# A change to a kernel

A Trainium2 kernel in raw Bass. Each change is traced through the code before it is run; then its result is given, and at the end why.

## The inputs

From the reference program:

~~~python
kernel_name = 'mk_vit_tower_d1_tok_img2048_r4_cd74d9'
~~~

The reference program's inputs, by name, type and shape:

~~~text
x: float32 [16, 256, 64, 2]
L0_tok_log_dt: float32 [256]
L0_tok_B_ri: float32 [256, 64, 2]
L0_tok_inv_A_real: float32 [256, 64]
L0_tok_A_imag: float32 [256, 64]
L0_attn_w_qkv: float32 [512, 1536]
L0_attn_b_qkv: float32 [1536]
L0_attn_pool_q: float32 [4, 512]
L0_attn_w_lm_qkv: float32 [512, 1536]
L0_attn_b_lm_qkv: float32 [1536]
L0_attn_w_lm_out: float32 [512, 512]
L0_attn_b_lm_out: float32 [512]
L0_attn_w_l2t_q: float32 [512, 512]
L0_attn_b_l2t_q: float32 [512]
L0_attn_w_l2t_out: float32 [512, 512]
L0_attn_b_l2t_out: float32 [512]
L0_attn_w_lm_kv: float32 [512, 1024]
L0_attn_b_lm_kv: float32 [1024]
L0_attn_w_out: float32 [512, 512]
L0_attn_b_out: float32 [512]
L0_attn_w_gate: float32 [512, 32]
L0_attn_b_gate: float32 [32]
L0_ffn_w_gate: float32 [2048, 512]
L0_ffn_w_up: float32 [2048, 512]
L0_ffn_w_down: float32 [512, 2048]
~~~

## The kernel

This version passes the check below. Parts that the changes do not touch are left out, as marked.

~~~python
import math
from contextlib import ExitStack, contextmanager
import concourse.bass as bass
import numpy as np
from concourse import mybir
ALU = mybir.AluOpType
ACT = mybir.ActivationFunctionType
AX = mybir.AxisListType
F32 = mybir.dt.float32
BF16 = mybir.dt.bfloat16
FP8 = mybir.dt.float8e4
U32 = mybir.dt.uint32
P = 128
BATCH = 16
TOK = 256
D = 512
NST = 64
H = 32
DH = 16
M = 4
S = 64
# ... lines 22 to 24 left out
I = 2048
KC = D // P
QB = 32
EPS_LN = 1e-5
EPS_SM = 1e-9
SCALE = DH ** -0.5
# ... lines 31 to 68 left out
class Steps:
    def __init__(self, eng, sem, per=0, turn=None):
        self.eng, self.sem, self.per, self.turn, self.n = eng, sem, per, turn, 0
    def mark(self, ins):
        ins.then_inc(self.sem, 1)
        self.n += 1
        return self.n
# ... lines 76 to 79 left out
    def end(self):
        assert self.n == self.per, f"steps per turn: {self.n}"
class PerTile:
    def __init__(self, sem, per=1):
        self.sem, self.per = sem, per
    def credit(self, eng):
        eng.sem_inc(self.sem, 2 * self.per)
    def upto(self, t, j=None):
        return t * self.per + (2 * self.per + (self.per if j is None else j))
    def done(self, t, back):
        return t * self.per + (3 - back) * self.per
def tokenizer(nc, A, consts_d, h_d):
# ... lines 92 to 94 left out
    with ctx:
        def sb(name, shape, dt=F32):
            return ctx.enter_context(nc.sbuf_tensor(name, shape, dt))
        def sem(name):
            return nc.alloc_semaphore(name)
# ... lines 100 to 107 left out
        par = sb("tk_par", [P, 4, TOK])
# ... lines 109 to 118 left out
        ps = [ctx.enter_context(nc.psum_tensor(f"tk_ps{i}", [P, 512], F32)) for i in range(8)]
# ... lines 120 to 122 left out
        def c(name):
            a, b = CAT[name]
            return cst[:, a:b]
        ident = c("ident")
# ... lines 127 to 374 left out
def three_parts(nc, dve, st, row, parts, tmp):
    st(dve.tensor_copy(parts[0:1, 0], row))
    st(dve.tensor_tensor(tmp, row, parts[0:1, 0], ALU.subtract))
    st(dve.tensor_copy(parts[0:1, 1], tmp))
    st(dve.tensor_tensor(tmp, tmp, parts[0:1, 1], ALU.subtract))
    st(dve.tensor_copy(parts[0:1, 2], tmp))
class PoolAttention:
    def __init__(self, nc, ctx, name):
        def sb(n, shape, dt=F32):
            return ctx.enter_context(nc.sbuf_tensor(f"{name}_{n}", shape, dt))
        def count(n, per=1):
            return PerTile(nc.alloc_semaphore(f"{name}_{n}"), per)
# ... lines 387 to 390 left out
        self.pT = sb("pT", [P, 2, P])
# ... lines 392 to 423 left out
    def tensor_transpose(self, pe, t, bank, ident):
        pe.wait_ge(self.prob.sem, self.prob.upto(t))
        pe.transpose(bank[:, P:2 * P], self.pa[:].rearrange("p b s -> p (b s)"), ident).then_inc(self.ptp.sem, 1)
    def scalar_copy(self, act, t, bank):
        act.wait_ge(self.ptp.sem, self.ptp.upto(t))
        act.wait_ge(self.sums.sem, self.sums.done(t, 1))
# ... lines 430 to 438 left out
    def vector_pick(self, dve, t, bank, headm, out):
        dve.wait_ge(self.sums.sem, self.sums.upto(t))
        dve.wait_ge(self.lm.sem, self.lm.done(t, 1))
        dve.tensor_tensor(self.lmx[:].rearrange("p c b h m -> p (c b) h m"),
                          bank[:, 0:256].rearrange("p (c h m) -> p c h m", c=8, h=8),
                          headm[:, None, :, None].to_broadcast([P, 8, 8, M]), ALU.mult).then_inc(self.read.sem, 1)
# ... lines 445 to 448 left out
def attention_local(nc, A, K, h_s, q_s, k_s, v_s, o_s):
    ctx = ExitStack()
    with ctx:
        def sb(name, shape, dt=F32):
            return ctx.enter_context(nc.sbuf_tensor("al_" + name, shape, dt))
        def sem(name):
            return nc.alloc_semaphore("al_" + name)
        def count(name, per=1):
            return PerTile(sem(name), per)
        c = K.c
        ident = c("ident")
# ... lines 460 to 468 stand in the diff
        caus = sb("caus", [P, 8, S], BF16)
        hx = sb("hx", [P, 2, D])
        bn = sb("bn", [P, 2, 6])
        mv = sb("mv", [P, 2, 2])
# ... lines 473 to 477 left out
        xT = sb("xT", [P, 2, KC, P])
        r1 = sb("r1", [P, 2 * H, DH])
        r2 = sb("r2", [P, 2 * H, DH])
        qk = sb("qk", [P, 2 * D])
        tg = sb("tg", [P, H])
        omg = sb("omg", [P, 2, H])
        v = sb("v", [P, 2, D])
        vbd = sb("vbd", [P, 2, 2, 4, KC, 2, DH + 1])
        qT = sb("qT", [P, 2, KC, P])
        kT = sb("kT", [P, 2, KC, P])
# ... lines 488 to 504 stand in the diff
        st_r, xn_r, xt_p, xT_r, vg_a, vg_b, vs_r, v_r, tg_r = (count(n) for n in (
            "stc", "xnc", "xtp", "xTc", "vga", "vgb", "vsc", "vc", "tgc"))
        k_p, q_p, kr_r, qr_r, ks_r, qs_r = (count(n) for n in ("kp", "qp", "ropek", "ropeq", "ksum", "qsum"))
        qT_p, qT_r, kT_p, kT_r, kbd_r, pv_p, o_r = (count(n) for n in (
            "qTp", "qTc", "kTp", "kTc", "kbdc", "pvp", "oc"))
        s_p = count("sp", 4)
        mx_r = count("mxc")
        sub_r = count("sub", 2)
# ... lines 513 to 518 stand in the diff
        s_dset = sem("s_dset")
        s_tick = sem("s_tick")
        wq_in, wx_r, wv_r, we_r = count("wq_in", 48), count("wx"), count("wv"), count("we")
        wq_r, wt_p, wt_r = count("wq", 3), count("wtp", 3), count("wtr", 3)
        s_pw = sem("s_pw")
        att = PoolAttention(nc, ctx, "ap")
        def weight_sources(n):
            wg_, wu_, wd_ = A["L0_ffn_w_gate"], A["L0_ffn_w_up"], A["L0_ffn_w_down"]
            m = n % BATCH
            return (wg_[bass.ds(m * P, P), :], wu_[bass.ds(m * P, P), :],
                    wd_[bass.ds((m % 4) * P, P), bass.ds((m // 4) * D, D)])
# ... lines 530 to 574 stand in the diff
                    sp.wait_ge(v_r.sem, v_r.upto(t))
                    sp.dma_start(row(v_s), v[:, T]).then_inc(v_out[T].sem, 16)
                    sp.wait_ge(kT_r.sem, kT_r.upto(t))
# ... lines 578 to 584 stand in the diff
                            sp.wait_ge(xn_r.sem, xn_r.upto(i * 2 + 4 + U))
# ... lines 586 to 596 stand in the diff
            pool.memset(att.pT[:], 0.0).then_inc(att.zeroed, 1)
            ks_r.credit(pool)
            qs_r.credit(pool)
            def rope_sums(t):
                for part, ready, free, out in ((1, kr_r, kT_p, ks_r), (0, qr_r, qT_p, qs_r)):
                    pool.wait_ge(ready.sem, ready.upto(t))
                    pool.wait_ge(free.sem, free.done(t, 1))
                    heads = slice(part * H, (part + 1) * H)
                    pool.tensor_tensor(qk[:, part * D:(part + 1) * D].rearrange("p (h d) -> p h d", d=DH), r1[:, heads],
                                       r2[:, heads], ALU.add).then_inc(out.sem, 1)
            def scaled(n):
                pool.wait_ge(wx_r.sem, wx_r.upto(n))
                for u in range(3):
                    ins = pool.tensor_tensor(blocks(qv[:, u]), blocks(qwt[:, u]), spread(qinv[:, 16 * u:16 * u + 16]),
                                             ALU.mult)
                ins.then_inc(wv_r.sem, 1)
            def rounded(n, units, ls):
                pool.wait_ge(we_r.sem, we_r.upto(n))
                for u in units:
# ... lines 616 to 639 stand in the diff
            act.wait_ge(att.zeroed, 1)
            def turned(t, T):
                act.wait_ge(xt_p.sem, xt_p.upto(t))
                act.activation(xT[:, T].rearrange("p c t -> p (c t)"), ps[:, 6], ACT.Copy).then_inc(xT_r.sem, 1)
            def normalised(t, T):
                act.wait_ge(xt_p.sem, xt_p.done(t, 2))
                act.activation(xn[:, T], hx[:, T], ACT.Identity, bias=nmr[:, T:T + 1], scale=y1[:, T:T + 1]
                               ).then_inc(xn_r.sem, 1)
            def values(t, i, T):
                act.wait_ge(vg_a.sem, vg_a.upto(t))
                act.wait_ge(v_out[T].sem, v_out[T].done(i, 1))
                act.activation(v[:, T, 0:half], ps[:, 2, 0:half], ACT.Copy)
                act.wait_ge(qr_r.sem, qr_r.done(t, 1))
                act.activation(tg[:], ps[:, 2, half:half + H], ACT.Tanh, scale=0.5).then_inc(tg_r.sem, 1)
                act.wait_ge(vg_b.sem, vg_b.upto(t))
                act.activation(v[:, T, half:], ps[:, 3, 0:half], ACT.Copy).then_inc(vs_r.sem, 1)
            def paired_values(t, T):
                act.wait_ge(vs_r.sem, vs_r.upto(t))
                vx = v[:, T].rearrange("p (c g r d) -> p g c r d", c=KC, g=4, r=2)
                for b in range(2):
                    for r in range(2):
                        ins = act.activation(vbd[r * S:(r + 1) * S, T, b, :, :, r, 0:DH],
                                             vx[b * S:(b + 1) * S, :, :, r], ACT.Copy)
# ... lines 663 to 670 stand in the diff
                    normalised(n * 2 + T, T)
                if n == 0:
                    turned(0, 0)
# ... lines 674 to 682 stand in the diff
                    act.wait_ge(s_p.sem, s_p.done(t, 1))
                    for r in range(2):
                        ins = act.activation(kbd[:, :, :, r].rearrange("p c b s -> p (c b) s"),
                                             ps[:, 5].rearrange("p (c s) -> p c s", s=S), ACT.Copy,
                                             scale=kpar[:, r:r + 1])
# ... lines 688 to 700 stand in the diff
                    for g in range(2):
                        act.wait_ge(sub_r.sem, sub_r.upto(t, g + 1))
                        act.activation(p[:, g], p[:, g], ACT.Exp).then_inc(exp_r.sem, 1)
                    act.wait_ge(mx_r.sem, mx_r.upto(t))
                    act.wait_ge(pt_p.sem, pt_p.done(t, 1))
                    for g in (2, 3):
                        for hd in range(8):
                            ins = act.activation(p[:, g, hd * S:(hd + 1) * S], ps[:, g, hd * S:(hd + 1) * S], ACT.Exp,
                                                 bias=mx[:, 8 * g + hd:8 * g + hd + 1])
                        ins.then_inc(exp_r.sem, 1)
                    att.scalar_copy(act, t, ps[:, 7])
                    for g in range(4):
# ... lines 713 to 735 stand in the diff
            def statistics(n, ls):
                dve.wait_ge(xn_r.sem, xn_r.done(n * 2 + 1, 2))
                for T in range(2):
                    dve.wait_ge(hx_in[T].sem, hx_in[T].upto(n))
                    ls.mark(dve.bn_stats(bn[:, T], hx[:, T]))
                ls.wait(ls.n)
                dve.sem_inc(s_tick, 1)
                ls.mark(dve.bn_aggr(mv[:, 0], bn[:, 0]))
                ls(dve.bn_aggr(mv[:, 1], bn[:, 1]))
                rsqrt_steps(dve, ls, mv[:, :, 1], ve[:], y1[:], y2[:])
                dve.scalar_tensor_tensor(nmr[:], mv[:, :, 0], -1.0, y1[:], ALU.mult, ALU.mult).then_inc(st_r.sem, 1)
            def rope(t, T, part):
                proj, ready, free = ((q_p, qr_r, qs_r), (k_p, kr_r, ks_r))[part]
                dve.wait_ge(proj.sem, proj.upto(t))
                dve.wait_ge(free.sem, free.done(t, 1))
# ... lines 751 to 759 left out
            def gates(t, i, T):
                dve.wait_ge(tg_r.sem, tg_r.upto(t))
                dve.wait_ge(o_out[T].sem, o_out[T].done(i, 1))
                dve.tensor_scalar(omg[:, T], tg[:], -0.5, 0.5, ALU.mult, ALU.add)
                dve.tensor_scalar(o[:, T, D:], tg[:], 0.5, 0.5, ALU.mult, ALU.add)
            def exponents(n, ls):
                dve.wait_ge(wq_in.sem, wq_in.upto(n))
                dve.wait_ge(wq_r.sem, wq_r.done(n, 1))
                block_exponents(dve, ls, qwt[:].rearrange("p u (k s) -> p (u k) s", s=QB), qeb[:], qinv[:], qback[:],
                                2, -2)
                ls.wait(ls.n)
                dve.sem_inc(wx_r.sem, 1)
            def binades(n, ls):
                dve.wait_ge(wv_r.sem, wv_r.upto(n))
                ls(dve.tensor_scalar(qe[:].bitcast(U32), qv[:].bitcast(U32), EXP_MASK, None, ALU.bitwise_and))
                ls.mark(dve.tensor_scalar(qe[:], qe[:], 1.0, ROUND / 2, ALU.max, ALU.mult))
                ls(dve.tensor_scalar(qv[:], qv[:], 6.0, -6.0, ALU.min, ALU.max))
                dve.sem_inc(we_r.sem, 1)
# ... lines 778 to 795 stand in the diff
                    dve.tensor_reduce(mx[:], ps[:, 0:4].rearrange("p b (h s) -> p (b h) s", s=S), AX.X, ALU.max,
                                      negate=True).then_inc(mx_r.sem, 1)
                    dve.wait_ge(mx_r.sem, mx_r.upto(t))
                    dve.wait_ge(pt_p.sem, pt_p.done(t, 1))
                    for g in range(2):
                        dve.tensor_tensor(p[:, g].rearrange("p (h s) -> p h s", s=S),
                                          ps[:, g].rearrange("p (h s) -> p h s", s=S),
# ... lines 803 to 813 stand in the diff
                    pv = ps[:, 0:2, 0:272].rearrange("p b (k r d) -> p b k r d", k=8, r=2)
                    for b in range(2):
                        ls.mark(dve.reciprocal(rden[:, 16 * b:16 * b + 16].rearrange("p (k r) -> p k r", r=2),
                                               pv[:, b, :, :, DH]))
# ... lines 818 to 821 left out
                    for g in range(4):
                        k0 = 4 * (g % 2)
                        ins = dve.tensor_tensor(
                            o[:, T, 0:D].rearrange("p (c g r d) -> p g c r d", c=KC, g=4, r=2)[:, g],
                            pv[:, g // 2, k0:k0 + 4, :, 0:DH],
# ... lines 827 to 879 stand in the diff
                        ins = pe.matmul(ps[32 * k:32 * k + 32, 7, 0:P], pqs[:, k].rearrange("p h m -> p (h m)"),
                                        kT[:, T, k], start=True, stop=True)
                    ins.then_inc(att.scores.sem, 1)
                    pe.wait_ge(qT_r.sem, qT_r.upto(t))
                    if T == 1:
# ... lines 885 to 891 stand in the diff
                    pe.wait_ge(kbd_r.sem, kbd_r.upto(t))
                    for k in range(KC):
                        for b in range(2):
                            for g in range(4):
                                rows = slice(32 * g, 32 * g + 32)
                                ins = pe.matmul(ps[b * S:(b + 1) * S, g, k * P:(k + 1) * P],
                                                qT[rows, T, k, b * S:(b + 1) * S],
                                                kbd[rows, k, b].rearrange("p r s -> p (r s)"),
# ... lines 900 to 918 stand in the diff
                        if g != 1:
                            pe.wait_ge(pt_a.sem, pt_a.upto(t, max(g + 1, 2)))
                        for k in range(KC):
                            for b in range(2):
                                kk = 4 * (g % 2) + k
                                ins = pe.matmul(ps[b * S:(b + 1) * S, g // 2, 34 * kk:34 * kk + 34],
                                                pT[:, g, k * P + b * S:k * P + (b + 1) * S],
# ... lines 926 to 931 stand in the diff
        def sb(name, shape, dt=F32):
            return ctx.enter_context(nc.sbuf_tensor("la_" + name, shape, dt))
        def sem(name):
            return nc.alloc_semaphore("la_" + name)
        c = K.c
        ident = c("ident")
# ... lines 938 to 940 left out
        kpar = sb("kpar", [P, 2])
# ... lines 942 to 946 left out
        pT = sb("pT", [P, 2, 4, 512])
# ... lines 948 to 951 left out
        ps = ctx.enter_context(nc.psum_tensor("la_ps", [P, 8, 512], F32))
        s_w, s_w2 = sem("w_in"), sem("w2_in")
        s_set, s_qk_p, s_qk, s_kbd, s_v_p, s_v = (sem(n) for n in ("set", "qkp", "qkc", "kbdc", "vp", "vc"))
# ... lines 955 to 959 left out
        def _(sp):
            sp.dma_start(w[:], A["L0_attn_w_lm_qkv"].rearrange("(c p) n -> p c n", p=P)).then_inc(s_w, 16)
            sp.dma_start(bqk[:], A["L0_attn_b_lm_qkv"][0:2 * D].rearrange("(c p) -> p c", p=P)).then_inc(s_w, 16)
            sp.dma_start(bv[:], A["L0_attn_b_lm_qkv"][2 * D:].partition_broadcast(P)).then_inc(s_w, 16)
            sp.dma_start(wo[:], A["L0_attn_w_lm_out"].rearrange("(c p) n -> p c n", p=P)).then_inc(s_w2, 16)
            sp.dma_start(bo[:], A["L0_attn_b_lm_out"].rearrange("(c p) -> p c", p=P)).then_inc(s_w2, 16)
            sp.dma_start(wq[:], A["L0_attn_w_l2t_q"].rearrange("(c p) n -> p c n", p=P)).then_inc(s_w2, 16)
            sp.dma_start(bq[:], A["L0_attn_b_l2t_q"].rearrange("(c p) -> p c", p=P)).then_inc(s_w2, 16)
        @block.scalar
        def _(act):
            act.wait_ge(s_w, 48)
# ... lines 971 to 986 left out
            dve.tensor_scalar(kpar[:], c("par"), SCALE, None, ALU.mult).then_inc(s_set, 1)
# ... lines 988 to 1035 left out
        def _(pe):
# ... lines 1037 to 1051 left out
            def scores(n):
# ... lines 1053 to 1058 left out
                for j in range(2):
                    for g in range(4):
                        rows = slice(32 * g, 32 * g + 32)
                        cc = 2 * hf + j
                        ins = pe.matmul(ps[:, 4 * u + g, j * 256:(j + 1) * 256], qkT[rows, cc, R * P:(R + 1) * P],
                                        kbd[rows, cc, R].rearrange("p r k -> p (r k)"), start=False, stop=True,
                                        skip_group_check=True)
# ... lines 1066 to 1103 left out
def landmarks_from_tokens(nc, K, k_s, v_s):
    ctx = ExitStack()
    with ctx:
        def sb(name, shape, dt=F32):
            return ctx.enter_context(nc.sbuf_tensor("lt_" + name, shape, dt))
        def sem(name):
            return nc.alloc_semaphore("lt_" + name)
# ... lines 1111 to 1116 left out
        pT = sb("pT", [P, 2, 2, 2, P])
        lmx = sb("lmx", [P, KC * Y, M, 8])
        ps = ctx.enter_context(nc.psum_tensor("lt_ps", [P, 6, 512], F32))
# ... lines 1120 to 1141 left out
        def _(act):
            act.wait_ge(s_zero, 1)
            def exp(i):
# ... lines 1145 to 1148 left out
                for y in range(Y):
                    ins = act.activation(pa[:, u, y], scores_b(u)[:, y * S:(y + 1) * S], ACT.Exp,
                                         bias=nmax[:, u, y:y + 1], accum_out=tot[:, u, y:y + 1])
# ... lines 1152 to 1257 left out
def landmark_keys(nc, A, K, gv_s):
    ctx = ExitStack()
    with ctx:
        def sb(name, shape, dt=F32):
            return ctx.enter_context(nc.sbuf_tensor("lk_" + name, shape, dt))
        def sem(name):
            return nc.alloc_semaphore("lk_" + name)
# ... lines 1265 to 1267 left out
        ps = ctx.enter_context(nc.psum_tensor("lk_ps", [P, 8, 512], F32))
        s_w, s_op, s_lm, s_kp, s_vp, s_v, s_out = (sem(n) for n in ("w", "op", "lm", "kp", "vp", "v", "out"))
# ... lines 1270 to 1316 left out
    st(eng.tensor_reduce(ebits.bitcast(F32), x, AX.X, ALU.max, apply_absolute_value=True))
# ... lines 1318 to 1330 left out
def attention_global(nc, A, K, h_s, q_s, o_s, gv_s, h1_s):
    ctx = ExitStack()
    with ctx:
        def sb(name, shape, dt=F32):
            return ctx.enter_context(nc.sbuf_tensor("ag_" + name, shape, dt))
        def sem(name):
            return nc.alloc_semaphore("ag_" + name)
        c = K.c
        ident = c("ident")
        w = sb("w", [P, KC, D])
        b_row, b_tmp = sb("b_row", [1, D]), sb("b_tmp", [1, D])
        b_parts, b3, ones3 = sb("b_parts", [1, 3, D], BF16), sb("b3", [3, D], BF16), sb("ones3", [3, P], BF16)
# ... lines 1343 to 1348 left out
        p, pT = sb("p", [P, 2, D]), sb("pT", [P, 2, KC, P])
# ... lines 1350 to 1357 left out
        ps = ctx.enter_context(nc.psum_tensor("ag_ps", [P, 7, 512], F32))
        psx = ctx.enter_context(nc.psum_tensor("ag_psx", [P, 8, P], BF16))
        s_w, s_wl, s_b3, s_set, s_d = (sem(n) for n in ("w_in", "wl", "b3s", "set", "d"))
        q_in, o_in, h_in, g_in, gv_in, h1_out = (sem(n) for n in ("q_in", "o_in", "h_in", "g_in", "gv_in", "h1_out"))
        gbk_r, gbd_r, s_p, sub_r, exp_r, sg_r, pt_p, pt_r, pv_p, a2_r, a_r, at_p, at_r = (sem(n) for n in (
            "gbk", "gbd", "s", "sub", "exp", "sgr", "ptp", "ptr", "pv", "a2_r", "a_r", "atp", "atr"))
        op_p, h1_t, nm_r, xn_r, ex_r, xv_r, xq_r, xt_p, xt_r = (sem(n) for n in (
# ... lines 1365 to 1372 left out
        def _(sp):
# ... lines 1374 to 1379 left out
            def values(i):
                if i:
                    sp.wait_ge(gbd_r, i)
                for r in range(8):
                    sp.dma_start(gvr[r * NL:(r + 1) * NL], gv_s[i * NL:(i + 1) * NL]).then_inc(gv_in, 16)
            def gates(i):
                if i:
                    sp.wait_ge(sg_r, i)
                sp.dma_start(gate[:], rows_of(o_s, i)[:, :, D:]).then_inc(g_in, 16)
# ... lines 1389 to 1439 left out
        def _(act):
# ... lines 1441 to 1447 left out
            def values(i):
                act.wait_ge(gv_in, 128 * (i + 1))
                if i:
                    act.wait_ge(pv_p, i)
                rows = gvr[:].rearrange("p (c h d) -> p c h d", c=KC, h=8)
                for n in range(8):
                    ins = act.activation(gvbd[:, :, n], rows[:, :, n], ACT.Copy, scale=c("headm")[:, n:n + 1])
                ins.then_inc(gbd_r, 1)
# ... lines 1456 to 1499 left out
        def _(dve):
# ... lines 1501 to 1509 left out
            blocks = lambda x: x.rearrange("p b (k s) -> p (b k) s", s=QB)
# ... lines 1511 to 1547 left out
            def statistics(i):
                ls.wait(ls.n)
                ls.mark(dve.bn_aggr(mv[:, 0], bn[:, 0]))
                ls(dve.bn_aggr(mv[:, 1], bn[:, 1]))
                rsqrt_steps(dve, ls, mv[:, :, 1], ve[:], y[:], t1[:])
                dve.scalar_tensor_tensor(nmr[:], mv[:, :, 0], -1.0, y[:], ALU.mult, ALU.mult).then_inc(nm_r, 1)
# ... lines 1554 to 1584 left out
        def _(pe):
            pe.wait_ge(s_w, 64)
            pe.wait_ge(s_set, 7)
            def project(i, T):
# ... lines 1589 to 1601 left out
            def turned(src, bank, out):
                for T in range(2):
                    for k in range(KC):
                        ins = pe.transpose(ps[:, bank + T, k * P:(k + 1) * P], src[:, T, k * P:(k + 1) * P], ident)
                ins.then_inc(out, 1)
# ... lines 1607 to 1616 left out
            def scores(i):
# ... lines 1618 to 1621 left out
                for T in range(2):
                    pe.matmul(ps[:, T], K.identb[:], gmask[:, T].rearrange("p h l -> p (h l)"), start=True,
                              stop=False, skip_group_check=True)
                    for k in range(KC):
                        ins = pe.matmul(ps[:, T, k * P:(k + 1) * P], qT[:, T, k],
                                        gkbd[:, k].rearrange("p h l -> p (h l)"), start=False, stop=True,
                                        skip_group_check=True)
# ... lines 1629 to 1661 left out
def ffn(nc, K, h1_s, out):
    ctx = ExitStack()
    with ctx:
        def sb(name, shape, dt=F32):
            return ctx.enter_context(nc.sbuf_tensor("ff_" + name, shape, dt))
        def count(name, per=1):
            return PerTile(nc.alloc_semaphore("ff_" + name), per)
# ... lines 1669 to 1684 left out
        s_d = nc.alloc_semaphore("ff_d")
# ... lines 1686 to 1705 left out
        def _(act):
# ... lines 1707 to 1712 left out
            def element(i, more):
                for j in range(NU):
                    q, u = i * NU + j, j % 2
                    act.wait_ge(zt_p.sem, zt_p.upto(q))
                    act.wait_ge(dn_p.sem, dn_p.done(q, 2))
                    act.activation(zT[:, u], psz[:, u], ACT.Copy).then_inc(zt_r.sem, 1)
                    if more or j < NU - 2:
                        silu(q + 2, u)
# ... lines 1721 to 1739 left out
        def _(dve):
# ... lines 1741 to 1762 left out
            def element(i, first):
                ls = Steps(dve, s_d, NU * 6, i)
                for j in range(NU):
                    unit(i, j, ls)
                    if j == 1 and not first:
                        result(i * 2 - 1, i - 1, 1)
                    if j == 3:
                        result(i * 2, i, 0)
                ls.end()
# ... lines 1772 to 1776 left out
        def _(pe):
            for q in (g_p, up_p, zt_p, dn_p):
                q.credit(pe)
            def project(bank, wT, done, t, hf):
                for n in range(2):
                    for k in range(KC):
                        ins = pe.matmul(bank[:, n], K.xqT[:, k, bass.ds(t * P, P)],
                                        wT[:, k, (2 * hf + n) * D:(2 * hf + n + 1) * D],
                                        start=(k == 0), stop=(k == KC - 1))
                ins.then_inc(done.sem, 1)
            def gates(q, t, hf):
                pe.wait_ge(sg_r.sem, sg_r.done(q, 1))
                project(gate, K.wgT, g_p, t, hf)
# ... lines 1790 to 1806 left out
            def element(i, more):
                for j in range(NU):
                    q, u = i * NU + j, j % 2
                    ahead = more or j < NU - 2
                    t2, hf2 = i * 2 + (j + 2) // 2, j % 2
                    if ahead:
                        gates(q + 2, t2, hf2)
                    transposes(q, u)
                    if ahead:
                        ups(q + 2, t2, hf2)
                    down(q, i * 2 + j // 2, j // 2, j % 2, u)
# ... lines 1818 to 1823 left out
class Kept:
    def __init__(self, nc, ctx):
        self.cst = ctx.enter_context(nc.sbuf_tensor("cst", [P, NCONST], F32))
        self.identb = ctx.enter_context(nc.sbuf_tensor("identb", [P, P], BF16))
# ... lines 1828 to 1836 left out
    def c(self, name):
        a, b = CAT[name]
        return self.cst[:, a:b]
def load_constants(nc, K, consts_d):
    with nc.semaphore("kc_in") as s_in, nc.semaphore("kc_set") as s_set, nc.Block() as block:
# ... lines 1842 to 1848 left out
            dve.tensor_copy(K.identb[:], K.c("ident")).then_inc(s_set, 1)
@contextmanager
def phase(nc):
    before = nc.snapshot_sems()
# ... lines 1853 to 1855 left out
def build(nc, A, consts_d, out):
# ... lines 1857 to 1859 left out
    h_s = scratch("h_s", (TOK, BATCH, D))
    q_s, k_s, v_s = (scratch(n, (NT, P, D)) for n in ("q_s", "k_s", "v_s"))
    o_s = scratch("o_s", (NT, P, D + H))
    with ExitStack() as ctx:
# ... lines 1864 to 1866 left out
        K = Kept(nc, ctx)
# ... lines 1868 to 1878 left out
        with nc.sbuf_tensor("xqT", [P, KC, NT * P], BF16) as K.xqT:
# ... lines 1880 to 1910 left out
~~~

## The check

Each version is built for the chip and then run in the instruction-level simulator with its race detector on. The run must end, and the outputs must be finite and agree with the reference within bounds. A version can fail by a data race, a semaphore race, a deadlock, NaN or inf, wrong values, a read of memory that it has not written, or a refusal by the build. The simulator fills memory that was never written with NaN and refuses most reads of bytes that still belong to an earlier tile.

## Change 1, to the kernel above

~~~diff
--- before.py
+++ after.py
@@ -460,9 +460,7 @@
         w = sb("w", [P, KC, 3 * D + H])
         half = D // 2
         gate0 = 2 * D + half
-        b_parts = sb("b_parts", [1, 3, 3 * D + H], BF16)
-        b3 = sb("b3", [3, 3 * D + H], BF16)
-        ones3 = sb("ones3", [3, P], BF16)
+        bias_rows = sb("bias_rows", [P, 3 * D + H])
         pq = sb("pq", [P, KC, M])
         pqs = sb("pqs", [P, KC, 8, M])
         kpar = sb("kpar", [P, 2])
@@ -488,17 +486,19 @@
         kbd = sb("kbd", [P, KC, 2, 2, S])
         p = sb("p", [P, 4, 512])
         pT = sb("pT", [P, 4, 512])
-        b_row, b_tmp = (x[0:1].rearrange("p g n -> p (g n)")[:, 0:3 * D + H] for x in (pT, p))
         mx = sb("mx", [P, H])
         rden = sb("rden", [P, H])
         rg = sb("rg", [P, H])
         o = sb("o", [P, 2, D + H])
-        qwt, qv, qe, qq = (sb(n, [P, 3, D]) for n in ("qwt", "qv", "qe", "qq"))
+        qwt, qv, qe = (sb(n, [P, 3, D]) for n in ("qwt", "qv", "qe"))
+        qg, qu, qd = sb("qg", [P, D], BF16), sb("qu", [P, D]), sb("qd", [P, D], BF16)
+        qq = (qg, qu, qd)
         qeb, qinv, qback = sb("qeb", [P, 48], U32), sb("qinv", [P, 48]), sb("qback", [P, 48])
         ps = ctx.enter_context(nc.psum_tensor("al_ps", [P, 8, 512], F32))
         s_w = sem("s_w")
+        s_wqk = sem("s_wqk")
         s_wl = sem("s_wl")
-        s_b3 = sem("s_b3")
+        s_b = sem("s_b")
         s_set = sem("s_set")
         s_pset = sem("s_pset")
         hx_in = [count(f"hx_in{u}", 16) for u in range(2)]
@@ -513,6 +513,8 @@
         exp_r = count("exp", 4)
         pt_p = count("ptp", 4)
         pt_a = count("pta", 4)
+        bk_r, bq_r, bv_r = (count(n) for n in ("bias_k", "bias_q", "bias_v"))
+        s_bits = sem("bits")
         v_out, qk_out, o_out = ([count(f"{n}_out{T}", per) for T in range(2)] for n, per in (
             ("v", 16), ("qk", 32), ("o", 16)))
         s_d = sem("s_d")
@@ -530,45 +532,45 @@
         def weight_targets(n):
             return (K.wgT[:, :, bass.ds(n * P, P)], K.wuT[:, :, bass.ds(n * P, P)],
                     K.wdT[:, bass.ds((n // 4) * KC, KC), bass.ds((n % 4) * P, P)])
+        def half_bank(bank):
+            return ps[:, bank, 0:D // 2].bitcast(BF16)
         blocks = lambda x: x.rearrange("p (k s) -> p k s", s=QB)
         spread = lambda x: x[:, :, None].to_broadcast([P, 16, QB])
         block = ctx.enter_context(nc.Block())
         @block.sync
         def _(sp):
+            for q in (*hx_in, *v_out, *qk_out, *o_out):
+                q.credit(sp)
+            for T in range(2):
+                sp.dma_start(hx[:, T], h_s[T * P:(T + 1) * P, 0]).then_inc(hx_in[T].sem, 16)
+            bias = A["L0_attn_b_qkv"]
+            sp.dma_start(bias_rows[:, 0:gate0], bias[0:gate0].partition_broadcast(P)).then_inc(s_b, 16)
+            sp.dma_start(bias_rows[:, gate0 + H:], bias[gate0:].partition_broadcast(P)).then_inc(s_b, 16)
+            sp.dma_start(bias_rows[:, gate0:gate0 + H], A["L0_attn_b_gate"].partition_broadcast(P)).then_inc(s_b, 16)
             wv = A["L0_attn_w_qkv"].rearrange("(c p) n -> p c n", p=P)
-            sp.dma_start(w[:, :, 0:gate0], wv[:, :, 0:gate0]).then_inc(s_w, 16)
+            sp.dma_start(w[:, :, 2 * D:gate0], wv[:, :, 2 * D:gate0]).then_inc(s_w, 16)
             sp.dma_start(w[:, :, gate0 + H:], wv[:, :, gate0:]).then_inc(s_w, 16)
             sp.dma_start(w[:, :, gate0:gate0 + H], A["L0_attn_w_gate"].rearrange("(c p) n -> p c n", p=P)
                          ).then_inc(s_w, 16)
-            bias = A["L0_attn_b_qkv"].rearrange("(a n) -> a n", a=1)
-            sp.dma_start(b_row[:, 0:gate0], bias[:, 0:gate0]).then_inc(s_wl, 16)
-            sp.dma_start(b_row[:, gate0 + H:], bias[:, gate0:]).then_inc(s_wl, 16)
-            sp.dma_start(b_row[:, gate0:gate0 + H], A["L0_attn_b_gate"].rearrange("(a n) -> a n", a=1)
-                         ).then_inc(s_wl, 16)
+            sp.dma_start(w[:, :, D:2 * D], wv[:, :, D:2 * D]).then_inc(s_wqk, 16)
+            sp.dma_start(w[:, :, 0:D], wv[:, :, 0:D]).then_inc(s_wqk, 16)
             for cc in range(KC):
                 sp.dma_start(pq[:, cc], A["L0_attn_pool_q"][:, cc * P:(cc + 1) * P].rearrange("m p -> p m")
                              ).then_inc(s_wl, 16)
-            for q in (*hx_in, *v_out, *qk_out, *o_out):
-                q.credit(sp)
             def tokens(n, T):
                 sp.dma_start(hx[:, T], h_s[T * P:(T + 1) * P, bass.ds(n % BATCH, 1)].rearrange("p a d -> p (a d)")
                              ).then_inc(hx_in[T].sem, 16)
-            for T in range(2):
-                sp.dma_start(hx[:, T], h_s[T * P:(T + 1) * P, 0]).then_inc(hx_in[T].sem, 16)
             wq_in.credit(sp)
             def weights(n):
                 sp.wait_ge(wv_r.sem, wv_r.done(n, 1))
                 for u, x in enumerate(weight_sources(n)):
                     sp.dma_start(qwt[:, u], x).then_inc(wq_in.sem, 16)
             weights(0)
-            sp.wait_ge(s_b3, 1)
-            for k in range(3):
-                sp.dma_start(b3[k:k + 1], b_parts[0:1, k]).then_inc(s_w, 16)
             for n in (1, 2):
                 for T in range(2):
                     sp.wait_ge(xn_r.sem, xn_r.upto((n - 1) * 2 + T))
                     sp.dma_start(hx[:, T], h_s[T * P:(T + 1) * P, n]).then_inc(hx_in[T].sem, 16)
-            with sp.Fori(0, BATCH) as i:
+            def element(i, last=False):
                 for T in range(2):
                     t = i * 2 + T
                     row = lambda x: x[bass.ds(t, 1)].rearrange("a p d -> (a p) d")
@@ -578,7 +580,9 @@
                     sp.dma_start(row(k_s), kT[:, T].rearrange("p c t -> p (c t)")).then_inc(qk_out[T].sem, 16)
                     sp.wait_ge(qT_r.sem, qT_r.upto(t))
                     sp.dma_start(row(q_s), qT[:, T].rearrange("p c t -> p (c t)")).then_inc(qk_out[T].sem, 16)
-                    if T == 0:
+                    if last:
+                        pass
+                    elif T == 0:
                         weights(i + 1)
                     else:
                         for U in range(2):
@@ -586,11 +590,14 @@
                             tokens(i + 3, U)
                     sp.wait_ge(o_r.sem, o_r.upto(t))
                     sp.dma_start(row(o_s), o[:, T]).then_inc(o_out[T].sem, 16)
+            with sp.Fori(0, BATCH - 1) as i:
+                element(i)
+            element(BATCH - 1, True)
             for q in (*v_out, *qk_out, *o_out):
                 sp.wait_ge(q.sem, q.upto(BATCH - 1))
             for q in hx_in:
-                sp.wait_ge(q.sem, q.upto(BATCH + 2))
-            sp.wait_ge(wq_in.sem, wq_in.upto(BATCH))
+                sp.wait_ge(q.sem, q.upto(BATCH + 1))
+            sp.wait_ge(wq_in.sem, wq_in.upto(BATCH - 1))
         @block.gpsimd
         def _(pool):
             pool.memset(vbd[:], 0.0).then_inc(s_pset, 1)
@@ -616,24 +623,29 @@
                     ls(pool.tensor_tensor(qv[:, u], qv[:, u], qe[:, u], ALU.add))
                     ls(pool.tensor_tensor(qv[:, u], qv[:, u], qe[:, u], ALU.subtract))
                     pool.wait_ge(wt_p.sem, wt_p.upto(n - 1, u + 1))
-                    pool.tensor_tensor(blocks(qq[:, u]), blocks(qv[:, u]), spread(qback[:, 16 * u:16 * u + 16]),
+                    pool.tensor_tensor(blocks(qq[u][:]), blocks(qv[:, u]), spread(qback[:, 16 * u:16 * u + 16]),
                                        ALU.mult).then_inc(wq_r.sem, 1)
             wv_r.credit(pool)
             wq_r.credit(pool)
             scaled(0)
             rope_sums(0)
-            with pool.Fori(0, BATCH) as i:
+            def element(i, last=False):
                 ls = Steps(pool, s_pw, 6, i)
                 for T in range(2):
                     pool.wait_ge(s_p.sem, s_p.upto(i * 2 + T))
                     rounded(i, (range(2), range(2, 3))[T], ls)
+                    if last and T == 1:
+                        continue
                     rope_sums(i * 2 + T + 1)
                     if T == 1:
                         scaled(i + 1)
                 ls.end()
+            with pool.Fori(0, BATCH - 1) as i:
+                element(i)
+            element(BATCH - 1, True)
         @block.scalar
         def _(act):
-            for q in (xn_r, xT_r, vs_r, v_r, tg_r, qT_r, kT_r, kbd_r, exp_r, pt_a, wt_r):
+            for q in (xn_r, xT_r, vs_r, v_r, tg_r, qT_r, kT_r, kbd_r, exp_r, pt_a, wt_r, bk_r, bq_r, bv_r):
                 q.credit(act)
             att.credits(None, act, None)
             act.wait_ge(s_pset, 1)
@@ -663,8 +675,21 @@
                 ins.then_inc(v_r.sem, 1)
             def weights_out(i, u, bank):
                 act.wait_ge(wt_p.sem, wt_p.upto(i, u + 1))
-                act.activation(weight_targets(i)[u], ps[:, bank].rearrange("p (k r) -> p k r", k=KC), ACT.Copy
+                act.activation(weight_targets(i)[u], (ps[:, bank] if u == 1 else half_bank(bank)).rearrange(
+                    "p (k r) -> p k r", k=KC), ACT.Copy
                                ).then_inc(wt_r.sem, 1)
+            def key_bias():
+                act.activation(ps[:, 5], bias_rows[:, D:2 * D], ACT.Copy).then_inc(bk_r.sem, 1)
+            def query_bias():
+                act.activation(ps[:, 4], bias_rows[:, 0:D], ACT.Copy).then_inc(bq_r.sem, 1)
+            def value_bias():
+                act.activation(ps[:, 2, 0:half + H], bias_rows[:, 2 * D:gate0 + H], ACT.Copy)
+                act.activation(ps[:, 3, 0:half], bias_rows[:, gate0 + H:], ACT.Copy).then_inc(bv_r.sem, 1)
+            act.wait_ge(s_bits, 1)
+            act.wait_ge(s_b, 48)
+            value_bias()
+            key_bias()
+            query_bias()
             for n in range(2):
                 act.wait_ge(st_r.sem, st_r.upto(n))
                 for T in range(2):
@@ -674,9 +699,12 @@
                     turned(1, 1)
             values(0, 0, 0)
             paired_values(0, 0)
-            with act.Fori(0, BATCH) as i:
+            act.wait_ge(vs_r.sem, vs_r.upto(0))
+            value_bias()
+            def element(i, last=False):
                 for T in range(2):
                     t = i * 2 + T
+                    more = not (last and T == 1)
                     act.wait_ge(kT_p.sem, kT_p.upto(t))
                     act.wait_ge(qk_out[T].sem, qk_out[T].done(i, 1))
                     act.activation(kT[:, T].rearrange("p c t -> p (c t)"), ps[:, 5], ACT.Copy).then_inc(kT_r.sem, 1)
@@ -688,13 +716,24 @@
                     ins.then_inc(kbd_r.sem, 1)
                     act.wait_ge(qT_p.sem, qT_p.upto(t))
                     act.activation(qT[:, T].rearrange("p c t -> p (c t)"), ps[:, 4], ACT.Copy).then_inc(qT_r.sem, 1)
-                    values(t + 1, i + T, 1 - T)
+                    if more:
+                        values(t + 1, i + T, 1 - T)
                     if T == 1:
                         weights_out(i, 1, 4)
+                    if more:
+                        act.wait_ge(kbd_r.sem, kbd_r.upto(t))
+                        key_bias()
+                        if T == 0:
+                            act.wait_ge(qT_r.sem, qT_r.upto(t))
+                        else:
+                            act.wait_ge(wt_r.sem, wt_r.upto(i, 2))
+                        query_bias()
                     att.scalar_exp(act, t, ps[:, 7])
-                    paired_values(t + 1, 1 - T)
-                    turned(t + 2, T)
-                    if T == 1:
+                    if more:
+                        paired_values(t + 1, 1 - T)
+                    if not last:
+                        turned(t + 2, T)
+                    if T == 1 and not last:
                         act.wait_ge(st_r.sem, st_r.upto(i + 2))
                         for U in range(2):
                             normalised(i * 2 + 4 + U, U)
@@ -713,23 +752,16 @@
                         act.wait_ge(pt_p.sem, pt_p.upto(t, g + 1))
                         act.activation(pT[:, g], ps[:, g], ACT.Copy).then_inc(pt_a.sem, 1)
                     weights_out(i, 2 * T, 6)
+                    if not last:
+                        act.wait_ge(pt_a.sem, pt_a.upto(t))
+                        value_bias()
+            with act.Fori(0, BATCH - 1) as i:
+                element(i)
+            element(BATCH - 1, True)
         @block.vector
         def _(dve):
             st = Steps(dve, s_dset)
-            dve.memset(ones3[:], 1.0).then_inc(s_set, 1)
-            dve.wait_ge(s_pset, 1)
-            for T in range(2):
-                dve.memset(vbd[0:S, T, :, :, :, 0, DH:DH + 1], 1.0)
-                ins = dve.memset(vbd[S:P, T, :, :, :, 1, DH:DH + 1], 1.0)
-            ins.then_inc(s_set, 1)
-            dve.wait_ge(s_wl, 16 * 7)
-            three_parts(nc, dve, st, b_row, b_parts, b_tmp)
             st.mark(dve.tensor_copy(caus[:], c("causal")[:, None, :].to_broadcast([P, 8, S])))
-            st.mark(dve.tensor_scalar(kpar[:], c("par"), SCALE, None, ALU.mult))
-            st(dve.tensor_tensor(pqs[:], pq[:, :, None, :].to_broadcast([P, KC, 8, M]),
-                                 c("headm")[:, None, :, None].to_broadcast([P, KC, 8, M]), ALU.mult))
-            st(dve.tensor_scalar(pqs[:], pqs[:], SCALE, None, ALU.mult))
-            dve.sem_inc(s_b3, 1)
             for q in (st_r, kr_r, qr_r, mx_r, sub_r, o_r):
                 q.credit(dve)
             att.credits(None, None, dve)
@@ -778,18 +810,29 @@
             wx_r.credit(dve)
             we_r.credit(dve)
             statistics(0, st)
+            dve.wait_ge(s_pset, 1)
+            for T in range(2):
+                dve.memset(vbd[0:S, T, :, :, :, 0, DH:DH + 1], 1.0)
+                ins = dve.memset(vbd[S:P, T, :, :, :, 1, DH:DH + 1], 1.0)
+            ins.then_inc(s_set, 1)
+            dve.wait_ge(s_wl, 16 * 4)
+            st.mark(dve.tensor_scalar(kpar[:], c("par"), SCALE, None, ALU.mult))
+            st(dve.tensor_tensor(pqs[:], pq[:, :, None, :].to_broadcast([P, KC, 8, M]),
+                                 c("headm")[:, None, :, None].to_broadcast([P, KC, 8, M]), ALU.mult))
+            dve.tensor_scalar(pqs[:], pqs[:], SCALE, None, ALU.mult).then_inc(s_set, 1)
+            statistics(1, st)
             exponents(0, st)
-            statistics(1, st)
             gates(0, 0, 0)
             rope(0, 0, 1)
             rope(0, 0, 0)
-            with dve.Fori(0, BATCH) as i:
+            def element(i, last=False):
                 ls = Steps(dve, s_d, 32, i)
                 for T in range(2):
                     t = i * 2 + T
+                    more = not (last and T == 1)
                     if T == 0:
                         binades(i, ls)
-                    else:
+                    elif not last:
                         statistics(i + 2, ls)
                     att.vector_max(dve, t, ps[:, 7])
                     dve.wait_ge(s_p.sem, s_p.upto(t))
@@ -803,11 +846,13 @@
                                           mx[:, 8 * g:8 * g + 8, None].to_broadcast([P, 8, S]), ALU.add
                                           ).then_inc(sub_r.sem, 1)
                     att.vector_norm(dve, t, ls)
-                    rope(t + 1, 1 - T, 1)
-                    if T == 1:
+                    if more:
+                        rope(t + 1, 1 - T, 1)
+                    if T == 1 and not last:
                         exponents(i + 1, ls)
-                    gates(t + 1, i + T, 1 - T)
-                    rope(t + 1, 1 - T, 0)
+                    if more:
+                        gates(t + 1, i + T, 1 - T)
+                        rope(t + 1, 1 - T, 0)
                     att.vector_pick(dve, t, ps[:, 7, 256:], c("headm"), lambda b: K.lmfT[
                         :, :, bass.ds(i * NL + (2 * T + b) * M, M)])
                     dve.wait_ge(pv_p.sem, pv_p.upto(t))
@@ -827,53 +872,70 @@
                             rg[:, 8 * g:8 * g + 8].rearrange("p (c r) -> p c r", r=2)[:, :, :, None]
                             .to_broadcast([P, KC, 2, DH]), ALU.mult)
                     ins.then_inc(o_r.sem, 1)
-                ls.end()
+                if not last:
+                    ls.end()
+            with dve.Fori(0, BATCH - 1) as i:
+                element(i)
+            element(BATCH - 1, True)
         @block.tensor
         def _(pe):
             for q in (xt_p, vg_a, vg_b, k_p, q_p, qT_p, kT_p, s_p, pt_p, pv_p, wt_p):
                 q.credit(pe)
             att.credits(pe, None, None)
-            pe.wait_ge(s_w, 16 * 6)
-            pe.wait_ge(s_set, 2)
-            pe.wait_ge(s_dset, 9)
+            pe.wait_ge(s_dset, 1)
+            def turned_in(out, x, k):
+                return pe.matmul(out, x, ident, start=(k == 0), stop=True, is_transpose=True, skip_group_check=True)
             def turn(t, T):
                 pe.wait_ge(xn_r.sem, xn_r.upto(t))
                 for k in range(KC):
                     ins = pe.transpose(ps[:, 6, k * P:(k + 1) * P], xn[:, T, k * P:(k + 1) * P], ident)
                 ins.then_inc(xt_p.sem, 1)
             def project(out, T, cols):
-                pe.matmul(out, ones3[:], b3[:, cols], start=True, stop=False)
                 for k in range(KC):
-                    ins = pe.matmul(out, xT[:, T, k], w[:, k, cols], start=False, stop=(k == KC - 1))
+                    ins = pe.matmul(out, xT[:, T, k], w[:, k, cols], start=False, stop=True, skip_group_check=True)
                 return ins
             def values(t, T):
                 pe.wait_ge(xT_r.sem, xT_r.upto(t))
-                pe.wait_ge(vs_r.sem, vs_r.done(t, 1))
+                pe.wait_ge(bv_r.sem, bv_r.upto(t))
                 project(ps[:, 2, 0:half + H], T, slice(2 * D, gate0 + H)).then_inc(vg_a.sem, 1)
                 project(ps[:, 3, 0:half], T, slice(gate0 + H, 3 * D + H)).then_inc(vg_b.sem, 1)
             def weights(i, u, bank):
                 pe.wait_ge(wq_r.sem, wq_r.upto(i, u + 1))
                 for k in range(KC):
-                    ins = pe.transpose(ps[:, bank, k * P:(k + 1) * P], qq[:, u, k * P:(k + 1) * P], ident)
+                    if u == 1:
+                        ins = turned_in(ps[:, bank, k * P:(k + 1) * P], qu[:, k * P:(k + 1) * P], k)
+                    else:
+                        ins = pe.transpose(half_bank(bank)[:, k * P:(k + 1) * P], qq[u][:, k * P:(k + 1) * P],
+                                           K.identb[:])
                 ins.then_inc(wt_p.sem, 1)
+            for bank in (2, 3, 5, 4):
+                ins = pe.matmul(ps[:, bank], K.identb[:], caus[:].rearrange("p h s -> p (h s)"), start=True, stop=True)
+            ins.then_inc(s_bits, 1)
             turn(0, 0)
             pe.wait_ge(xT_r.sem, xT_r.upto(0))
             turn(1, 1)
+            pe.wait_ge(s_w, 16 * 3)
             values(0, 0)
+            pe.wait_ge(s_wqk, 16 * 2)
+            pe.wait_ge(s_set, 2)
+            pe.wait_ge(bk_r.sem, bk_r.upto(0))
             project(ps[:, 5], 0, slice(D, 2 * D)).then_inc(k_p.sem, 1)
+            pe.wait_ge(bq_r.sem, bq_r.upto(0))
             project(ps[:, 4], 0, slice(0, D)).then_inc(q_p.sem, 1)
-            with pe.Fori(0, BATCH) as i:
+            def element(i, last=False):
                 for T in range(2):
                     t = i * 2 + T
+                    more = not (last and T == 1)
                     pe.wait_ge(ks_r.sem, ks_r.upto(t))
                     for k in range(KC):
-                        ins = pe.transpose(ps[:, 5, k * P:(k + 1) * P], qk[:, D + k * P:D + (k + 1) * P], ident)
+                        ins = turned_in(ps[:, 5, k * P:(k + 1) * P], qk[:, D + k * P:D + (k + 1) * P], k)
                     ins.then_inc(kT_p.sem, 1)
                     pe.wait_ge(qs_r.sem, qs_r.upto(t))
                     for k in range(KC):
-                        ins = pe.transpose(ps[:, 4, k * P:(k + 1) * P], qk[:, k * P:(k + 1) * P], ident)
+                        ins = turned_in(ps[:, 4, k * P:(k + 1) * P], qk[:, k * P:(k + 1) * P], k)
                     ins.then_inc(qT_p.sem, 1)
-                    values(t + 1, 1 - T)
+                    if more:
+                        values(t + 1, 1 - T)
                     pe.wait_ge(kT_r.sem, kT_r.upto(t))
                     pe.wait_ge(att.read.sem, att.read.done(t, 1))
                     for k in range(KC):
@@ -885,7 +947,7 @@
                         weights(i, 1, 4)
                     pe.wait_ge(o_r.sem, o_r.done(t, 1))
                     for g in range(4):
-                        if g == 2:
+                        if g == 2 and more:
                             pe.wait_ge(vs_r.sem, vs_r.upto(t + 1))
                         pe.matmul(ps[:, g], K.identb[:], caus[:].rearrange("p h s -> p (h s)"),
                                   start=True, stop=False, skip_group_check=True)
@@ -900,19 +962,22 @@
                                                 start=False, stop=True, skip_group_check=True)
                     ins.then_inc(s_p.sem, 4)
                     pe.wait_ge(wt_r.sem, wt_r.upto(i, 1) if T else wt_r.done(i, 1))
-                    turn(t + 2, T)
-                    project(ps[:, 5], 1 - T, slice(D, 2 * D)).then_inc(k_p.sem, 1)
-                    if T == 1:
-                        pe.wait_ge(wt_r.sem, wt_r.upto(i, 2))
-                    project(ps[:, 4], 1 - T, slice(0, D)).then_inc(q_p.sem, 1)
+                    if not last:
+                        turn(t + 2, T)
+                    if more:
+                        pe.wait_ge(bk_r.sem, bk_r.upto(t + 1))
+                        project(ps[:, 5], 1 - T, slice(D, 2 * D)).then_inc(k_p.sem, 1)
+                        pe.wait_ge(bq_r.sem, bq_r.upto(t + 1))
+                        project(ps[:, 4], 1 - T, slice(0, D)).then_inc(q_p.sem, 1)
                     att.tensor_transpose(pe, t, ps[:, 7], ident)
                     for g in range(4):
                         pe.wait_ge(exp_r.sem, exp_r.upto(t, g + 1))
                         for k in range(KC):
-                            ins = pe.transpose(ps[:, g, k * P:(k + 1) * P], p[:, g, k * P:(k + 1) * P], ident)
+                            ins = turned_in(ps[:, g, k * P:(k + 1) * P], p[:, g, k * P:(k + 1) * P], k)
                         ins.then_inc(pt_p.sem, 1)
                     att.tensor_sums(pe, t, ps[:, 7, 256:], v[:, T])
-                    pe.wait_ge(xT_r.sem, xT_r.upto(t + 2))
+                    if not last:
+                        pe.wait_ge(xT_r.sem, xT_r.upto(t + 2))
                     weights(i, 2 * T, 6)
                     pe.wait_ge(v_r.sem, v_r.upto(t))
                     for g in range(4):
@@ -926,6 +991,9 @@
                                                 vbd[:, T, b, g, k].rearrange("p r d -> p (r d)"),
                                                 start=True, stop=True)
                     ins.then_inc(pv_p.sem, 1)
+            with pe.Fori(0, BATCH - 1) as i:
+                element(i)
+            element(BATCH - 1, True)
 def landmark_attention(nc, A, K, L):
     ctx = ExitStack()
     with ctx:
~~~

### Trace

1. Hunks in order.
- Buffers: `b_parts`, `b3`, `ones3`, `b_row`, `b_tmp` go; `bias_rows` [P, 1568] fp32 comes. `qq` splits into `qg` (BF16), `qu` (F32), `qd` (BF16).
- Semaphores: `s_wqk`, `s_b`, `bk_r`, `bq_r`, `bv_r`, `s_bits` come; `s_b3` goes.
- `half_bank`: a BF16 view of 256 fp32 columns of a bank.
- sync: DMA order, broadcast biases, split weight loads, last trip peeled, final waits changed.
- gpsimd: `qq[u][:]`, peeled trip.
- scalar: writes biases into banks 5, 4, 2, 3; peeled trip.
- vector: set-up reordered, `statistics(1)` before `exponents(0)`, peeled trip.
- tensor: `turned_in`, `project` with `start=False`, four matmuls raising `s_bits`, peeled trip.

2. Space. Removed per partition: 9408 + 3136 + 256 + 6144 = 18944 B. Added: 6272 + 1024 + 2048 + 1024 = 10368 B. The footprint shrinks.

3. Do the first projections find the written bits set? `for bank in (2, 3, 5, 4)` runs `pe.matmul(ps[:, bank], K.identb[:], caus[:]...)` over 128 partitions and 512 columns with `start=True`. By the Trainium skill's PSUM page that clears the bank's bits and then sets every column written, and ScalarE writes leave bits alone. ACT writes the biases after `act.wait_ge(s_bits, 1)`; PE completes matmuls in order, so the increment on the last covers all four. `project` then adds to the bias. The operand `caus` is the first `st.mark`, and PE waits `s_dset >= 1`; VectorE is FIFO, so no other increment can be the first.

4. Do the bits stay set in bank 5 on later trips? Between projections, the only PE writes are `turned_in(ps[:, 5, ...], ..., k)`. k=0 has `start=True` and clears the bank, then sets columns 0-127. k=1..3 have `start=False`, find clear bits, overwrite and set. After k=3 all 512 columns are set. The page says an fp32 transpose sets bits. A plain transpose that started a group for each k would leave only the last 128 columns set, which this helper avoids.

5. Bank 4: same for qT. At T=1 `weights(i, 1, 4)` also writes it, and u=1 takes `turned_in` with fp32 `qu`, so bits end set. A BF16 transpose would not set them, but only u=0 and u=2 use that, in bank 6. Bank 6 holds only transposes, which need no accumulation.

6. Banks 2 and 3: `caus` with `start=True`, scores added, then `turned_in` over p for g=2,3: all columns set. The pv matmuls write `ps[..., g // 2, ...]`, banks 0 and 1 only. `value_bias` then `values` with `start=False` add correctly.

7. Count of `bv_r` (`upto(t)` = t+3, credit 2). ACT makes one before the loop, one after `values(0, 0, 0)`, and two for each of elements 0 to 14: 32. PE waits for t = 0..31, and the 32nd (end of t=29) serves `values(31)`. `bk_r`: one initially, one per `more` turn, 1 + 31 = 32, consumed at `upto(0)`..`upto(31)`. `bq_r` is the same.

8. Is `value_bias` ordered against other users of banks 2 and 3? It follows `act.wait_ge(pt_a.sem, pt_a.upto(t))`, so ACT's copies are finished; these waited for `pt_p`, hence for PE's transposes, which waited for `exp_r`, hence after the DVE reduction. PE next touches them in `values`, behind `bv_r`. Then g=2 waits `vs_r.upto(t + 1)`. At t=31 that wait is skipped, but no values are made for 32; the last uses were t=30's copies, which PE awaited through `pt_a.upto(t, max(g + 1, 2))`. The pre-loop second `value_bias` waits `vs_r.upto(0)`.

9. Is `key_bias` ordered? It waits `kbd_r.upto(t)`, after ACT's reads of bank 5, which follow `kT_p`. The DVE rope's read of bank 5 ended before `ks_r`, which PE awaited before its transposes. `query_bias` waits `qT_r.upto(t)` at T=0 and `wt_r.upto(i, 2)` at T=1, after `weights_out(i, 1, 4)`. The removed PE wait on `wt_r.upto(i, 2)` is therefore implied by `bq_r`; the removed `vs_r.done` is implied by `bv_r`.

10. Can the new waits form a cycle? ACT at turn t: kT, kbd, qT, `values(t+1)`, unit 1 out, biases, exp. PE: transposes, values, pool scores, `weights(i, 1, 4)`, scores, `turn`, then the `bk_r` wait. All ACT needs before the biases PE has issued earlier. `wq_r.upto(i, 2)` comes from gpsimd after `s_p.upto(2i)`, turn T=0. Start-up: ACT needs `s_bits`, which needs PE, which needs DVE's first copy. `statistics(1)` needs only normalised tokens 0 and 1 and the second load; SP passes `weights(0)` on the `wv_r` credit. No cycle.

11. Set-up reads. `s_wl` now has four DMAs and DVE waits 64. `kpar` is marked, and `st(...)` on `pqs` precedes the final multiply that raises `s_set` to 2; the body of `st` is left out, but its use elsewhere orders dependent ops. PE waits `s_set >= 2` before the key projection, and ACT reads `kpar` after `kT_p`. `s_w` 3 × 16, `s_wqk` 2 × 16 and `s_b` 48 cover every column: 0:512, 512:1024, 1024:1280, gate 32, last 256.

12. Peeled trip. SP loads tokens up to 14 + 3 = 17, and waits `upto(BATCH + 1)` = 17. Weights go up to 15. At i=14 `statistics(16)` and `normalised(32, 33)` run; `xt_p.done(33, 2)` = 34 = credit 2 + 32 turns, met by `turn(31)`. In the last element `values(31)` has xT from `turned(31)` at i=14. Bank 6 for `weights(15, 0, 6)` is guarded by `wt_r.done(15, 1)` and by the `xT_r` wait in `values(31)`. gpsimd still makes six steps; DVE makes fewer, and `ls.end()` is skipped while its counts stay consecutive.

13. Legality of the new operands. `qg` and `qd` are BF16 outputs of an elementwise multiply; `qback` is a block scale and the six-limit grid has few mantissa bits, so BF16 should hold the products. BF16 transposes use `K.identb` and a BF16 output, with unit step and even runs, which the page calls right; ScalarE may read BF16 in PSUM. `ACT.Copy` writes fp32 to PSUM, which is allowed. The resizing `bitcast` and `is_transpose=True` are builder behaviour that no line settles; nothing printed refuses them.

14. Weighing. No fault was found. The riskiest access is the `start=False` projection over ScalarE-written biases, closed by `start=(k == 0)` in `turned_in`, with `s_bits` for the first turn, and ordered by `bk_r`, `bq_r`, `bv_r`. The forecast is a pass, with leftover doubt over the builder's handling of the transpose flag and the bitcast.

Verdict before the run: it passes the check (chance of passing: 77 in 100).

### Result

The version passed the check. It also gave the right result on a Trainium2 chip.

## Why change 1 passed

A near version failed with a semaphore race:

~~~text
SemaphoreRace: PE (I-2533) waits for semaphore $102 al_s_w >= 48, which can be met by SP (I-1332) (incremented it to 16), SP (I-1333) (incremented it to 32), SP (I-1334) (incremented it to 48) and also by SP (I-1334) (incremented it to 48), SP (I-1335) (incremented it to 64), SP (I-1336) (incremented it to 80): on hardware the wait may pass after either.
~~~

From that version to this one (the hunks that bear on the fault; 4 others are left out):

~~~diff
--- before.py
+++ after.py
@@ -491,8 +491,11 @@
         rg = sb("rg", [P, H])
         o = sb("o", [P, 2, D + H])
-        qwt, qv, qe, qq = (sb(n, [P, 3, D]) for n in ("qwt", "qv", "qe", "qq"))
+        qwt, qv, qe = (sb(n, [P, 3, D]) for n in ("qwt", "qv", "qe"))
+        qg, qu, qd = sb("qg", [P, D], BF16), sb("qu", [P, D]), sb("qd", [P, D], BF16)
+        qq = (qg, qu, qd)
         qeb, qinv, qback = sb("qeb", [P, 48], U32), sb("qinv", [P, 48]), sb("qback", [P, 48])
         ps = ctx.enter_context(nc.psum_tensor("al_ps", [P, 8, 512], F32))
         s_w = sem("s_w")
+        s_wqk = sem("s_wqk")
         s_wl = sem("s_wl")
         s_b = sem("s_b")
@@ -548,6 +553,6 @@
             sp.dma_start(w[:, :, gate0:gate0 + H], A["L0_attn_w_gate"].rearrange("(c p) n -> p c n", p=P)
                          ).then_inc(s_w, 16)
-            sp.dma_start(w[:, :, D:2 * D], wv[:, :, D:2 * D]).then_inc(s_w, 16)
-            sp.dma_start(w[:, :, 0:D], wv[:, :, 0:D]).then_inc(s_w, 16)
+            sp.dma_start(w[:, :, D:2 * D], wv[:, :, D:2 * D]).then_inc(s_wqk, 16)
+            sp.dma_start(w[:, :, 0:D], wv[:, :, 0:D]).then_inc(s_wqk, 16)
             for cc in range(KC):
                 sp.dma_start(pq[:, cc], A["L0_attn_pool_q"][:, cc * P:(cc + 1) * P].rearrange("m p -> p m")
@@ -907,5 +917,5 @@
             pe.wait_ge(s_w, 16 * 3)
             values(0, 0)
-            pe.wait_ge(s_w, 16 * 5)
+            pe.wait_ge(s_wqk, 16 * 2)
             pe.wait_ge(s_set, 2)
             pe.wait_ge(bk_r.sem, bk_r.upto(0))
~~~

The place most easily broken is the first value projection, which starts before all of `w` has landed. In the near version the loads of columns `D:2 * D` and `0:D` also incremented `s_w`, giving five increments of 16, while PE waited `16 * 3` before `values(0, 0)`.

The message shows that 48 could be met by I-1332, I-1333 and I-1334, or by I-1334, I-1335 and I-1336. The message counts five increments, and the key and query loads are printed directly after the gate load, so I-1334 is the gate load and I-1335 and I-1336 are the key and query loads. The second set would let PE read value columns that had not landed.

The deciding rule is the Trainium skill's DMA page: completion is not FIFO per issuing engine, and increments from DMAs in flight on one semaphore can fill another's count. The message states the same for this wait.

Here the two later loads use `.then_inc(s_wqk, 16)`. So `s_w` receives three increments in all, and 48 is its full total; `s_wqk` receives two, and PE waits `16 * 2` before the key projection. Neither wait stops at a partial count. The `s_b` wait of 48 and the `s_wl` wait of 64 are full totals too.

The trace in hindsight. The forecast was right. Steps 3 to 9 carried the verdict on the bias seeding: the transposes leave banks 5, 4, 2 and 3 with every column's bit set, and `bk_r`, `bq_r` and `bv_r` are each raised 32 times beyond their credit of 2. Step 11 held the point the near run tests, "`s_w` 3 × 16, `s_wqk` 2 × 16", but used it only for column coverage and did not ask whether other loads could fill the 48. Step 11 leaned on the left-out body of `st`, and step 13 on an assumption about `qback` and on builder behaviour. The pass settles that the build takes the bitcast and the transpose flag and that the BF16 weights pass the check; the chip run also gave the right result.

To carry over. When a load is split so that compute may start on its first part, check that every increment which a wait on a DMA semaphore does not count is ordered after that wait or after the increments that it counts; a later part whose increments are ordered after neither needs its own semaphore.
